# Pre-LayerNorm relational graph convolution with degree normalisation and residual scatter-add

A Trainium2 kernel in raw Bass, and a series of changes to it. Each change is traced through the code, then its result is given.

The 25000 edges are cut into 196 tiles of 128, four tiles to a group, and each engine walks the 49 groups through `groups` with two alternating buffers. The tensor engine transposes the edge tables, counts source degrees with one-hot matmuls, forms per-edge basis coefficients from one-hot edge types, multiplies the normalised rows by the bases and adds up messages that share a source inside a group. GpSimd gathers rows of `x` and entries of the degree table, then scatter-adds the group sums into `out`, which the sync queue has filled with `x`. The vector and scalar engines do the layer norm, the inverse roots, the coefficient-weighted sums and the PSUM copies. Every order between engines, and most orders inside one, rests on hand-written semaphore counts.

## The reference

~~~python
import numpy as np
import jax
import jax.numpy as jnp
def _softmax(x, axis=-1):
    return jax.nn.softmax(x, axis=axis)
def _gelu(x):
    return jax.nn.gelu(x, approximate=True)
def _silu(x):
    return jax.nn.silu(x)
def _sigmoid(x):
    return jax.nn.sigmoid(x)
def _layernorm(x, axis=-1, eps=1e-05):
    m = jnp.mean(x, axis=axis, keepdims=True)
    v = jnp.var(x, axis=axis, keepdims=True)
    return (x - m) / jnp.sqrt(v + eps)
def _scatter_add(tgt, idx, src, axis=0):
    return tgt.at[idx].add(src)
def _segment_sum(src, seg, n):
    return jax.ops.segment_sum(src, seg, n)
kernel_name = 'mk_gnn_preln_d1_gnn_r64_054b67'
def setup_inputs(seed: int=0):
    np.random.seed(seed)
    _w = jnp.asarray
    def _rec_inputs():
        import jax
        import jax.numpy as jnp
        _gk = jax.random.key(seed)
        x = -0.0005207 + 1.001 * jax.random.normal(jax.random.fold_in(_gk, 1), (100000, 128), jnp.float32)
        src = jax.random.randint(jax.random.fold_in(_gk, 2), (25000,), 0, 100000, jnp.int32)
        dst = jnp.minimum((100000 * jax.random.uniform(jax.random.fold_in(_gk, 3), (25000,)) ** 2.0).astype(jnp.int32), 99999)
        _o = jnp.argsort(dst, stable=True)
        src = src[_o]
        dst = dst[_o]
        edge_type_50 = jax.random.randint(jax.random.fold_in(_gk, 12), (25000,), 0, 50, jnp.int32)
        return (x, src, dst, edge_type_50)
    x, src, dst, edge_type_50 = _rec_inputs()
    def _L0_gnn_setup():
        import jax, jax.numpy as jnp
        import numpy as np
        N_ENT = 256
        N_REL = 50
        D = 128
        B = 4
        E = 4096
        key = jax.random.key(seed)
        k1, k2, k3, k4, k5, k6 = jax.random.split(key, 6)
        x = jax.random.normal(k1, (N_ENT, D), dtype=jnp.float32)
        bases = jax.random.normal(k2, (B, D, D), dtype=jnp.float32) * 0.05
        comps = jax.random.normal(k3, (N_REL, B), dtype=jnp.float32)
        alpha = jax.random.normal(k4, (N_REL, 1), dtype=jnp.float32)
        edge_index = jax.random.randint(k5, (2, E), 0, N_ENT, dtype=jnp.int64)
        edge_type = jax.random.randint(k6, (E,), 0, N_REL, dtype=jnp.int64)
        return {'x': x, 'bases': bases, 'comps': comps, 'alpha': alpha, 'edge_index': edge_index, 'edge_type': edge_type}
    _L0_gnn_all = _L0_gnn_setup()
    _L0_gnn_in = {k: v for k, v in _L0_gnn_all.items() if k in ('bases', 'comps', 'alpha')}
    del _L0_gnn_all
    return {'x': x, 'src': src, 'dst': dst, 'edge_type_50': edge_type_50, 'L0_gnn_bases': _L0_gnn_in['bases'], 'L0_gnn_comps': _L0_gnn_in['comps'], 'L0_gnn_alpha': _L0_gnn_in['alpha']}
def reference(x, src, dst, edge_type_50, L0_gnn_bases, L0_gnn_comps, L0_gnn_alpha):
    import jax
    import jax.numpy as jnp
    def _L0_gnn_ref(x, bases, comps, alpha, edge_index, edge_type):
        import jax, jax.numpy as jnp
        import numpy as np
        N_ENT = 256
        N_REL = 50
        D = 128
        B = 4
        E = 4096
        n = x.shape[0]
        row, col = (edge_index[0], edge_index[1])
        ones = jnp.ones(row.shape, x.dtype)
        deg = jax.ops.segment_sum(ones, row, num_segments=n)
        deg_inv = jnp.where(deg > 0, jax.lax.rsqrt(jnp.maximum(deg, 1.0)), 0.0)
        norm = deg_inv[row] * deg_inv[col]
        h_j = x[col]
        c_e = comps[edge_type]
        hj_b = c_e[:, :, None] * h_j[:, None, :]
        msg = jnp.einsum('ebd,bdf->ef', hj_b, bases)
        msg = msg * alpha[edge_type] * norm[:, None]
        out = jax.ops.segment_sum(msg, row, num_segments=n)
        return out
    edge_index = jnp.stack([src, dst])
    h = jnp.maximum(_layernorm(x, axis=-1), 0.0)
    x = x + _L0_gnn_ref(h, L0_gnn_bases, L0_gnn_comps, L0_gnn_alpha, edge_index, edge_type_50)
    return x
_drawn_inputs = setup_inputs
def setup_inputs(seed=0):
    import zlib
    import numpy as np
    out = dict(_drawn_inputs(seed))
    spreads = {}
    factors = {}
    for name, (base, spread) in spreads.items():
        noise = np.random.default_rng([zlib.crc32(name.encode()), seed]).standard_normal(out[name].shape)
        drawn = base * np.exp(spread * noise) if base else spread * noise
        out[name] = jnp.asarray(drawn.astype(out[name].dtype))
    for name, factor in factors.items():
        out[name] = (out[name] * factor).astype(out[name].dtype)
    return out
~~~

## The kernel

This version passes the check below.

~~~python
from contextlib import ExitStack
import concourse.bass as bass
from concourse import mybir
ALU = mybir.AluOpType
ACT = mybir.ActivationFunctionType
F32 = mybir.dt.float32
F16 = mybir.dt.float16
I32 = mybir.dt.int32
P = 128
GROUP = 4
EPS = 1e-5
def padded_rows(nodes):
    return -(-(nodes + GROUP * P + 1) // P) * P
def build(nc, x, src, dst, edge_type, bases, comps, alpha, out):
    N, D = x.shape
    E = src.shape[0]
    R, B = comps.shape
    TILES = -(-E // P)
    GROUPS = TILES // GROUP
    HALF = TILES // 2
    assert D == P and TILES == GROUPS * GROUP and TILES == 2 * HALF and HALF <= P and GROUPS % 2 == 1
    LAST_ROWS = E // P - HALF
    LAST_EDGES = E % P
    LAST_GROUP = E - (GROUPS - 1) * GROUP * P
    SPARE = N
    PAD_NODE = N + GROUP * P
    CHUNKS = 7
    CH = -(-(PAD_NODE // P + 1) // CHUNKS)
    CH += CH % 2
    HI = CHUNKS * CH
    BANK = 512
    TYPE_TILES = 7
    TYPE_STEPS = TILES // TYPE_TILES
    TYPE_EDGES = TYPE_TILES * P
    assert TYPE_STEPS * TYPE_TILES == TILES
    COPIES = 25
    COPY_ROWS = N // COPIES
    assert COPY_ROWS * COPIES == N
    degree_dram = nc.dram_tensor("degree_table", (HI * P, 1), F32, kind="Internal").ap()
    with ExitStack() as ctx:
        def sb(name, shape, dt=F32):
            return ctx.enter_context(nc.sbuf_tensor(name, shape, dt))
        def sem(name):
            return ctx.enter_context(nc.semaphore(name))
        table_i = sb("table_i", [HALF, 4, P], I32)
        table_f = sb("table_f", [HALF, 4, P])
        src_f = sb("src_f", [P, TILES])
        src_i = sb("src_i", [P, TILES], I32)
        dst_i = sb("dst_i", [P, TILES], I32)
        part_i = sb("part_i", [P, 2, TILES], I32)
        lo_f = sb("lo_f", [P, TILES])
        hi_f = sb("hi_f", [P, TILES])
        src_less_spare = sb("src_less_spare", [P, TILES])
        iota_i = sb("iota_i", [P, HI], I32)
        iota_h = sb("iota_h", [P, HI], F16)
        ident = sb("ident", [P, P])
        later = sb("later", [P, GROUP * P])
        eps = sb("eps", [P, 1])
        type_id_i = sb("type_id_i", [P, 1], I32)
        type_id = sb("type_id", [P, 1])
        spare_i = sb("spare_i", [P, GROUP], I32)
        spare = sb("spare", [P, GROUP])
        comps_sb = sb("comps_sb", [R, B])
        alpha_sb = sb("alpha_sb", [R, 1])
        scaled_comps = sb("scaled_comps", [R, B])
        type_row = sb("type_row", [R, 2, TYPE_EDGES], I32)
        type_hot = sb("type_hot", [R, 2, TYPE_EDGES])
        coef = sb("coef", [P, TILES, B])
        lo_hot = sb("lo_hot", [P, 2, GROUP, P], F16)
        hi_hot = sb("hi_hot", [P, 2, GROUP, HI], F16)
        degree = sb("degree", [P, HI])
        degree_turned = sb("degree_turned", [CH, CHUNKS, P])
        gather_idx = sb("gather_idx", [P, 2, GROUP], I32)
        gathered = sb("gathered", [P, 2, GROUP, D])
        rows = sb("rows", [P, TILES, D])
        look_idx = sb("look_idx", [P, 2, GROUP], I32)
        looked = sb("looked", [P, 2, GROUP])
        edge_degree = sb("edge_degree", [P, 2, TILES])
        inv_root = sb("inv_root", [P, 2, TILES])
        root = sb("root", [P, 2, TILES])
        stats = sb("stats", [P, TILES, 6])
        gap = sb("gap", [P, TILES])
        var = sb("var", [P, TILES])
        rstd = sb("rstd", [P, TILES])
        shift = sb("shift", [P, TILES])
        bases_sb = sb("bases_sb", [D, B, D])
        h = sb("h", [P, 2, GROUP, D])
        h_turned = sb("h_turned", [D, 2, GROUP, P])
        part_sum = sb("part_sum", [P, 2, GROUP, D])
        src_row = sb("src_row", [P, 2, GROUP * P], I32)
        same = sb("same", [P, 2, GROUP, GROUP * P])
        copies = sb("copies", [P, 2, GROUP])
        keep = sb("keep", [P, 2, GROUP])
        scatter_idx = sb("scatter_idx", [P, 2, GROUP], I32)
        sums = gathered
        pst = ctx.enter_context(nc.psum_tensor("pst", [P, 8, BANK], F32))
        copied = sem("copied")
        tables_loaded = sem("tables_loaded")
        padded = sem("padded")
        weights_loaded = sem("weights_loaded")
        iota_ready = sem("iota_ready")
        ident_ready = sem("ident_ready")
        ident_cleared = sem("ident_cleared")
        dve_step = sem("dve_step")
        table_float = sem("table_float")
        table_turned = sem("table_turned")
        idx_ready = sem("idx_ready")
        hot_ready = sem("hot_ready")
        hot_used = sem("hot_used")
        degree_copied = sem("degree_copied")
        degree_turned_ps = sem("degree_turned_ps")
        degree_ready = sem("degree_ready")
        degree_stored = sem("degree_stored")
        type_loaded = [sem(f"type_loaded{b}") for b in range(2)]
        type_hot_ready = sem("type_hot_ready")
        coef_ps = sem("coef_ps")
        coef_copied = sem("coef_copied")
        idx_staged = sem("idx_staged")
        row_gathered = [sem(f"row_gathered{b}") for b in range(2)]
        rows_kept = sem("rows_kept")
        look_staged = sem("look_staged")
        look_done = [sem(f"look_done{b}") for b in range(2)]
        look_kept = sem("look_kept")
        stats_ready = sem("stats_ready")
        root_in = sem("root_in")
        root_done = sem("root_done")
        norm_ready = sem("norm_ready")
        h_ready = sem("h_ready")
        h_turned_ps = sem("h_turned_ps")
        h_turned_ready = sem("h_turned_ready")
        product_ready = sem("product_ready")
        first_part = sem("first_part")
        second_part = sem("second_part")
        third_part = sem("third_part")
        message_ready = sem("message_ready")
        src_row_loaded = [sem(f"src_row_loaded{b}") for b in range(2)]
        same_ready = sem("same_ready")
        keep_ready = sem("keep_ready")
        scatter_idx_ready = sem("scatter_idx_ready")
        sums_ps = sem("sums_ps")
        sums_ready = sem("sums_ready")
        scattered = sem("scattered")
        pool_turn = sem("pool_turn")
        def groups(body, eng):
            body(0, 0)
            body(1, 1)
            with eng.Fori(0, GROUPS - 6, 2) as k:
                body(k + 2, 0)
                body(k + 3, 1)
            body(GROUPS - 3, 0)
            body(GROUPS - 2, 1)
            body(GROUPS - 1, 0)
        block = ctx.enter_context(nc.Block())
        @block.sync
        def _(sp):
            def load_table(slot, array):
                sp.dma_start(table_i[:, slot, :], array[0:HALF * P].rearrange("(t p) -> t p", p=P)) \
                    .then_inc(tables_loaded, 16)
                full = (HALF + LAST_ROWS) * P
                sp.dma_start(table_i[0:LAST_ROWS, slot + 1, :],
                             array[HALF * P:full].rearrange("(t p) -> t p", p=P)).then_inc(tables_loaded, 16)
                sp.dma_start(table_i[LAST_ROWS:LAST_ROWS + 1, slot + 1, 0:LAST_EDGES],
                             array[full:E].rearrange("(t p) -> t p", t=1)).then_inc(tables_loaded, 16)
            sp.wait_ge(padded, 3)
            load_table(0, dst)
            load_table(2, src)
            sp.dma_start(comps_sb[:], comps).then_inc(weights_loaded, 16)
            sp.dma_start(alpha_sb[:], alpha).then_inc(weights_loaded, 16)
            sp.dma_start(bases_sb[:], bases.rearrange("b d f -> d b f")).then_inc(weights_loaded, 16)
            for i in range(COPIES):
                a = i * COPY_ROWS
                sp.dma_start(out[a:a + COPY_ROWS, :].rearrange("(a b) d -> a (b d)", a=16),
                             x[a:a + COPY_ROWS, :].rearrange("(a b) d -> a (b d)", a=16)).then_inc(copied, 16)
            extra = out.shape[0] - N
            sp.dma_start(out[N:N + extra, :], x[0:extra, :]).then_inc(copied, 16)
            sp.wait_ge(degree_ready, CHUNKS)
            sp.dma_start(degree_dram.rearrange("(c r l) o -> r c (l o)", c=CHUNKS, l=P), degree_turned[:]) \
                .then_inc(degree_stored, 16)
            def load_src_row(i, b):
                last = isinstance(i, int) and i == GROUPS - 1
                if not (isinstance(i, int) and i < 2):
                    sp.wait_ge(same_ready, GROUP * (i - 1))
                n = LAST_GROUP if last else GROUP * P
                sp.dma_start(src_row[:, b, 0:n],
                             src[bass.ds(i * (GROUP * P), n)].rearrange("(o e) -> o e", o=1).to_broadcast([P, n])) \
                    .then_inc(src_row_loaded[b], 16)
            groups(load_src_row, sp)
            sp.wait_ge(copied, 16 * (COPIES + 1))
            sp.wait_ge(degree_stored, 16)
            sp.wait_ge(scattered, 16 * TILES)
        @block.gpsimd
        def _(pool):
            pool.iota(iota_i[:], [[1, HI]], base=0, channel_multiplier=0).then_inc(iota_ready, 1)
            pool.iota(type_id_i[:], [[0, 1]], base=0, channel_multiplier=1).then_inc(iota_ready, 1)
            pool.iota(spare_i[:], [[P, GROUP]], base=SPARE, channel_multiplier=1).then_inc(iota_ready, 1)
            pool.memset(ident[:], 0.0).then_inc(ident_cleared, 1)
            pool.memset(later[:], 1.0).then_inc(ident_cleared, 1)
            pool.wait_ge(ident_cleared, 2)
            pool.affine_select(out=ident[:], in_=ident[:], compare_op=ALU.not_equal, fill=1.0, base=0,
                               pattern=[[-1, P]], channel_multiplier=1).then_inc(ident_ready, 1)
            pool.affine_select(out=later[:, 0:P], in_=later[:, 0:P], compare_op=ALU.is_ge, fill=0.0, base=0,
                               pattern=[[1, P]], channel_multiplier=-1).then_inc(ident_ready, 1)
            pool.wait_ge(idx_ready, 1)
            def gather_rows(i, b):
                if not (isinstance(i, int) and i < 2):
                    pool.wait_ge(rows_kept, i - 1)
                pool.tensor_copy(gather_idx[:, b, :], dst_i[:, bass.ds(i * GROUP, GROUP)]).then_inc(idx_staged, 1)
                pool.wait_ge(idx_staged, i + 1)
                pool.sem_inc(pool_turn)
                for j in range(GROUP):
                    pool.indirect_dma_start(gathered[:, b, j, :], None, x,
                                            bass.IndirectOffsetOnAxis(ap=gather_idx[:, b, j:j + 1], axis=0)) \
                        .then_inc(row_gathered[b], 16)
            groups(gather_rows, pool)
            pool.wait_ge(degree_stored, 16)
            for side, index in enumerate((dst_i, src_i)):
                if side:
                    pool.wait_ge(idx_ready, 2)
                def look_up(i, b, side=side, index=index):
                    done = side * GROUPS
                    if not (isinstance(i, int) and done + i < 2):
                        pool.wait_ge(look_kept, done + i - 1)
                    q = (b + side) % 2
                    pool.tensor_copy(look_idx[:, q, :], index[:, bass.ds(i * GROUP, GROUP)]) \
                        .then_inc(look_staged, 1)
                    pool.wait_ge(look_staged, done + i + 1)
                    pool.sem_inc(pool_turn)
                    for j in range(GROUP):
                        pool.indirect_dma_start(looked[:, q, j:j + 1], None, degree_dram,
                                                bass.IndirectOffsetOnAxis(ap=look_idx[:, q, j:j + 1], axis=0)) \
                            .then_inc(look_done[q], 16)
                groups(look_up, pool)
            pool.wait_ge(copied, 16 * (COPIES + 1))
            def scatter(i, b):
                pool.wait_ge(scatter_idx_ready, i + 1)
                pool.wait_ge(sums_ready, GROUP * (i + 1))
                if not (isinstance(i, int) and i == 0):
                    pool.wait_ge(scattered, 16 * GROUP * i)
                pool.sem_inc(pool_turn)
                for j in range(GROUP):
                    pool.indirect_dma_start(out, bass.IndirectOffsetOnAxis(ap=scatter_idx[:, b, j:j + 1], axis=0),
                                            sums[:, b, j, :], None, bounds_check=out.shape[0] - 1,
                                            oob_is_err=True, compute_op=ALU.add).then_inc(scattered, 16)
            groups(scatter, pool)
        @block.vector
        def _(dve):
            steps = [0]
            def step(ins):
                steps[0] += 1
                ins.then_inc(dve_step, 1)
                dve.wait_ge(dve_step, steps[0])
            dve.memset(table_i[:, 1, :], 0).then_inc(padded, 1)
            dve.memset(table_i[:, 3, :], PAD_NODE).then_inc(padded, 1)
            dve.memset(eps[:], EPS).then_inc(padded, 1)
            dve.wait_ge(iota_ready, 3)
            dve.tensor_copy(iota_h[:], iota_i[:])
            dve.tensor_copy(type_id[:], type_id_i[:])
            step(dve.tensor_copy(spare[:], spare_i[:]))
            dve.wait_ge(tables_loaded, 16 * 6)
            dve.tensor_copy(table_f[:], table_i[:]).then_inc(table_float, 1)
            dve.wait_ge(table_turned, 1)
            turned = pst[:, 2, 0:4 * HALF].rearrange("p (k t) -> p k t", k=4)
            dve.tensor_copy(dst_i[:].rearrange("p (k t) -> p k t", k=2), turned[:, 0:2, :]).then_inc(idx_ready, 1)
            step(dve.tensor_copy(src_i[:].rearrange("p (k t) -> p k t", k=2), turned[:, 2:4, :]))
            step(dve.tensor_copy(src_f[:].rearrange("p (k t) -> p k t", k=2), turned[:, 2:4, :]))
            step(dve.tensor_scalar(part_i[:, 0, :], src_i[:], P.bit_length() - 1, None, ALU.logical_shift_right))
            step(dve.tensor_scalar(part_i[:, 1, :], src_i[:], P - 1, None, ALU.bitwise_and))
            dve.tensor_copy(hi_f[:], part_i[:, 0, :])
            step(dve.tensor_copy(lo_f[:], part_i[:, 1, :]))
            step(dve.tensor_tensor(src_less_spare[:].rearrange("p (g j) -> p g j", j=GROUP),
                                   src_f[:].rearrange("p (g j) -> p g j", j=GROUP),
                                   spare[:].rearrange("p (g j) -> p g j", g=1).to_broadcast([P, GROUPS, GROUP]),
                                   ALU.subtract))
            dve.nop().then_inc(idx_ready, 1)
            def hots(i, b):
                if not (isinstance(i, int) and i < 2):
                    dve.wait_ge(hot_used, GROUP * (i - 1))
                for j in range(GROUP):
                    t = i * GROUP + j
                    dve.tensor_scalar(lo_hot[:, b, j, :], iota_h[:, 0:P], lo_f[:, bass.ds(t, 1)], None,
                                      ALU.is_equal)
                    dve.tensor_scalar(hi_hot[:, b, j, :], iota_h[:], hi_f[:, bass.ds(t, 1)], None,
                                      ALU.is_equal).then_inc(hot_ready, 1)
            groups(hots, dve)
            dve.wait_ge(hot_used, TILES)
            dve.tensor_copy(degree[:, 0:BANK], pst[:, 0, :]).then_inc(degree_copied, 1)
            dve.tensor_copy(degree[:, BANK:HI], pst[:, 1, 0:HI - BANK]).then_inc(degree_copied, 1)
            for c in range(CHUNKS):
                dve.wait_ge(degree_turned_ps, min(c - c % 4 + 4, CHUNKS))
                dve.tensor_copy(degree_turned[:, c, :], pst[0:CH, 3 + c // 4, (c % 4) * P:(c % 4 + 1) * P]) \
                    .then_inc(degree_ready, 1)
            dve.wait_ge(weights_loaded, 16 * 3)
            step(dve.tensor_scalar(scaled_comps[:], comps_sb[:], alpha_sb[:, 0:1], None, ALU.mult))
            for s in range(TYPE_STEPS):
                b = s % 2
                dve.wait_ge(type_loaded[b], 16 * (s // 2 + 1))
                if s >= 2:
                    dve.wait_ge(coef_ps, s - 1)
                dve.tensor_scalar(type_hot[:, b, :], type_row[:, b, :], type_id[0:R, 0:1], None, ALU.is_equal) \
                    .then_inc(type_hot_ready, 1)
                if s >= 1:
                    copy_coef = s - 1
                    dve.wait_ge(coef_ps, copy_coef + 1)
                    dve.tensor_copy(coef[:, copy_coef * TYPE_TILES:s * TYPE_TILES, :],
                                    pst[:, 5 + copy_coef % 2, 0:TYPE_TILES * B]
                                    .rearrange("p (t b) -> p t b", b=B)).then_inc(coef_copied, 1)
            dve.wait_ge(coef_ps, TYPE_STEPS)
            step(dve.tensor_copy(coef[:, (TYPE_STEPS - 1) * TYPE_TILES:, :],
                                 pst[:, 5 + (TYPE_STEPS - 1) % 2, 0:TYPE_TILES * B]
                                 .rearrange("p (t b) -> p t b", b=B)))
            def row_stats(i, b):
                dve.wait_ge(rows_kept, i + 1)
                for j in range(GROUP):
                    t = i * GROUP + j
                    last = dve.bn_stats(stats[:, bass.ds(t, 1), :].rearrange("p a s -> p (a s)"),
                                        rows[:, bass.ds(t, 1), :].rearrange("p a d -> p (a d)"))
                last.then_inc(stats_ready, 1)
            groups(row_stats, dve)
            dve.wait_ge(stats_ready, GROUPS)
            mean0, spread0, mean1, spread1 = (stats[:, :, k] for k in (1, 2, 4, 5))
            step(dve.tensor_tensor(gap[:], mean0, mean1, ALU.subtract))
            step(dve.tensor_tensor(gap[:], gap[:], gap[:], ALU.mult))
            step(dve.tensor_tensor(var[:], spread0, spread1, ALU.add))
            step(dve.scalar_tensor_tensor(out=var[:], in0=gap[:], scalar=D / 4, in1=var[:], op0=ALU.mult,
                                          op1=ALU.add))
            step(dve.tensor_tensor(shift[:], mean0, mean1, ALU.add))
            dve.nop().then_inc(root_in, 1)
            dve.wait_ge(root_done, 1)
            step(dve.reciprocal(rstd[:], rstd[:]))
            step(dve.scalar_tensor_tensor(out=shift[:], in0=shift[:], scalar=-0.5, in1=rstd[:], op0=ALU.mult,
                                          op1=ALU.mult))
            dve.nop().then_inc(norm_ready, 1)
            def inverse_root(side):
                d = edge_degree[:, side, :]
                dve.wait_ge(look_kept, (side + 1) * GROUPS)
                step(dve.tensor_scalar(inv_root[:, side, :], d, 1.0, None, ALU.max))
                dve.nop().then_inc(root_in, 1)
                dve.wait_ge(root_done, 2 + side)
                step(dve.reciprocal(root[:, side, :], root[:, side, :]))
                step(dve.scalar_tensor_tensor(out=inv_root[:, side, :], in0=d, scalar=1.0, in1=root[:, side, :],
                                              op0=ALU.min, op1=ALU.mult))
            inverse_root(0)
            step(dve.tensor_tensor(coef[:], coef[:],
                                   inv_root[:, 0, :].rearrange("p (t o) -> p t o", o=1)
                                   .to_broadcast([P, TILES, B]), ALU.mult))
            dve.nop().then_inc(norm_ready, 1)
            def messages(i, b):
                for j in range(GROUP):
                    t = i * GROUP + j
                    u = pst[:, 4 + j, :].rearrange("p (b f) -> p b f", b=B)
                    c = coef[:, bass.ds(t, 1), :].rearrange("p a b -> p (a b)")
                    dve.wait_ge(first_part, t + 1)
                    dve.scalar_tensor_tensor(out=part_sum[:, b, j, :], in0=u[:, 1, :], scalar=c[:, 1:2],
                                             in1=part_sum[:, b, j, :], op0=ALU.mult, op1=ALU.add) \
                        .then_inc(second_part, 1)
                for j in range(GROUP):
                    t = i * GROUP + j
                    u = pst[:, 4 + j, :].rearrange("p (b f) -> p b f", b=B)
                    c = coef[:, bass.ds(t, 1), :].rearrange("p a b -> p (a b)")
                    dve.wait_ge(second_part, t + 1)
                    dve.scalar_tensor_tensor(out=part_sum[:, b, j, :], in0=u[:, 2, :], scalar=c[:, 2:3],
                                             in1=part_sum[:, b, j, :], op0=ALU.mult, op1=ALU.add) \
                        .then_inc(third_part, 1)
                for j in range(GROUP):
                    t = i * GROUP + j
                    u = pst[:, 4 + j, :].rearrange("p (b f) -> p b f", b=B)
                    c = coef[:, bass.ds(t, 1), :].rearrange("p a b -> p (a b)")
                    dve.wait_ge(third_part, t + 1)
                    dve.scalar_tensor_tensor(out=rows[:, bass.ds(t, 1), :].rearrange("p a d -> p (a d)"),
                                             in0=u[:, 3, :], scalar=c[:, 3:4],
                                             in1=part_sum[:, b, j, :], op0=ALU.mult, op1=ALU.add) \
                        .then_inc(message_ready, 1)
            groups(messages, dve)
            inverse_root(1)
            dve.nop().then_inc(norm_ready, 1)
            def same_src(i, b):
                if isinstance(i, int) and i == GROUPS - 1:
                    dve.wait_ge(same_ready, GROUP * (GROUPS - 2))
                    dve.memset(src_row[:, b, LAST_GROUP:], PAD_NODE).then_inc(padded, 1)
                    dve.wait_ge(padded, 4)
                dve.wait_ge(src_row_loaded[b], 16 * ((i - b) // 2 + 1) if isinstance(i, int) else
                            (i - b) * 8 + 16)
                if not (isinstance(i, int) and i < 2):
                    dve.wait_ge(sums_ps, i - 1)
                    dve.wait_ge(scattered, 16 * GROUP * (i - 1))
                for j in range(GROUP):
                    t = i * GROUP + j
                    w = (GROUP - j) * P
                    dve.scalar_tensor_tensor(out=same[:, b, j, 0:w], in0=src_row[:, b, j * P:],
                                             scalar=src_f[:, bass.ds(t, 1)], in1=later[:, 0:w],
                                             op0=ALU.is_equal, op1=ALU.mult,
                                             accum_out=copies[:, b, j:j + 1]).then_inc(same_ready, 1)
                dve.wait_ge(same_ready, GROUP * (i + 1))
                dve.scalar_tensor_tensor(out=keep[:, b, :], in0=copies[:, b, :], scalar=1.0,
                                         in1=src_less_spare[:, bass.ds(i * GROUP, GROUP)], op0=ALU.is_equal,
                                         op1=ALU.mult).then_inc(keep_ready, 1)
                dve.wait_ge(keep_ready, i + 1)
                dve.tensor_tensor(scatter_idx[:, b, :], keep[:, b, :], spare[:], ALU.add) \
                    .then_inc(scatter_idx_ready, 1)
            groups(same_src, dve)
        @block.scalar
        def _(act):
            def load_types(s):
                if s >= 2:
                    act.wait_ge(type_hot_ready, s - 1)
                n = min(TYPE_EDGES, E - s * TYPE_EDGES)
                act.dma_start(type_row[:, s % 2, 0:n],
                              edge_type[s * TYPE_EDGES:s * TYPE_EDGES + n].rearrange("(o e) -> o e", o=1)
                              .to_broadcast([R, n])).then_inc(type_loaded[s % 2], 16)
            load_types(0)
            load_types(1)
            def keep_rows(i, b):
                act.wait_ge(row_gathered[b], (i - b) * (8 * GROUP) + 16 * GROUP)
                act.activation(rows[:, bass.ds(i * GROUP, GROUP), :].rearrange("p t d -> p (t d)"),
                               gathered[:, b, :, :].rearrange("p t d -> p (t d)"), ACT.Copy) \
                    .then_inc(rows_kept, 1)
            groups(keep_rows, act)
            for s in range(2, TYPE_STEPS):
                load_types(s)
            act.wait_ge(root_in, 1)
            act.activation(rstd[:], var[:], ACT.Sqrt, bias=eps[:, 0:1], scale=1.0 / D).then_inc(root_done, 1)
            def keep_degrees(side):
                def keep_looked(i, b):
                    q = (b + side) % 2
                    before = (i - b) * (8 * GROUP) + 16 * GROUP
                    if side:
                        before = before + 16 * GROUP * ((GROUPS + 1) // 2 if q == 0 else GROUPS // 2)
                    act.wait_ge(look_done[q], before)
                    act.activation(edge_degree[:, side, bass.ds(i * GROUP, GROUP)], looked[:, q, :], ACT.Copy) \
                        .then_inc(look_kept, 1)
                groups(keep_looked, act)
                act.wait_ge(root_in, 2 + side)
                act.activation(root[:, side, :], inv_root[:, side, :], ACT.Sqrt).then_inc(root_done, 1)
            keep_degrees(0)
            def relu(i, b):
                if not (isinstance(i, int) and i < 2):
                    act.wait_ge(h_turned_ps, i - 1)
                for j in range(GROUP):
                    t = i * GROUP + j
                    last = act.activation(h[:, b, j, :], rows[:, bass.ds(t, 1), :].rearrange("p a d -> p (a d)"),
                                          ACT.Relu, bias=shift[:, bass.ds(t, 1)], scale=rstd[:, bass.ds(t, 1)])
                last.then_inc(h_ready, 1)
            def keep_turned(i, b):
                act.wait_ge(h_turned_ps, i + 1)
                if not (isinstance(i, int) and i < 2):
                    act.wait_ge(product_ready, GROUP * (i - 1))
                act.activation(h_turned[:, b, :, :].rearrange("p t e -> p (t e)"), pst[:, 2 + b, :], ACT.Copy) \
                    .then_inc(h_turned_ready, 1)
            def first(i, b, j):
                t = i * GROUP + j
                act.wait_ge(product_ready, t + 1)
                if not (isinstance(i, int) and i < 2):
                    act.wait_ge(message_ready, GROUP * (i - 1))
                act.activation(part_sum[:, b, j, :], pst[:, 4 + j, 0:D], ACT.Copy,
                               scale=coef[:, bass.ds(t, 1), :].rearrange("p a b -> p (a b)")[:, 0:1]) \
                    .then_inc(first_part, 1)
            act.wait_ge(norm_ready, 2)
            relu(0, 0)
            relu(1, 1)
            keep_turned(0, 0)
            def transform(i, b):
                first(i, b, 0)
                first(i, b, 1)
                if not (isinstance(i, int) and i + 1 >= GROUPS):
                    keep_turned(i + 1, 1 - b)
                if not (isinstance(i, int) and i + 2 >= GROUPS):
                    relu(i + 2, b)
                first(i, b, 2)
                first(i, b, 3)
            groups(transform, act)
            keep_degrees(1)
            act.wait_ge(norm_ready, 3)
            def scale_sums(i, b):
                act.wait_ge(sums_ps, i + 1)
                if not (isinstance(i, int) and i < 2):
                    act.wait_ge(scattered, 16 * GROUP * (i - 1))
                for j in range(GROUP):
                    act.activation(sums[:, b, j, :], pst[:, b, j * P:(j + 1) * P], ACT.Copy,
                                   scale=inv_root[:, 1, bass.ds(i * GROUP + j, 1)]).then_inc(sums_ready, 1)
            groups(scale_sums, act)
        @block.tensor
        def _(pe):
            pe.wait_ge(ident_ready, 2)
            pe.wait_ge(table_float, 1)
            for k in range(4):
                last = pe.transpose(pst[:, 2, k * HALF:(k + 1) * HALF], table_f[:, k, :], ident[0:HALF, 0:HALF])
            last.then_inc(table_turned, 1)
            def histogram(i, b):
                for j in range(GROUP):
                    t = i * GROUP + j
                    start = isinstance(i, int) and i == 0 and j == 0
                    stop = isinstance(i, int) and i == GROUPS - 1 and j == GROUP - 1
                    pe.wait_ge(hot_ready, t + 1)
                    pe.matmul(pst[:, 0, :], lo_hot[:, b, j, :], hi_hot[:, b, j, 0:BANK], start=start, stop=stop)
                    pe.matmul(pst[:, 1, 0:HI - BANK], lo_hot[:, b, j, :], hi_hot[:, b, j, BANK:HI],
                              start=start, stop=stop).then_inc(hot_used, 1)
            groups(histogram, pe)
            pe.wait_ge(degree_copied, 2)
            for c in range(CHUNKS):
                pe.transpose(pst[0:CH, 3 + c // 4, (c % 4) * P:(c % 4 + 1) * P], degree[:, c * CH:(c + 1) * CH],
                             ident[:]).then_inc(degree_turned_ps, 1)
            for s in range(TYPE_STEPS):
                b = s % 2
                pe.wait_ge(type_hot_ready, s + 1)
                if s >= 2:
                    pe.wait_ge(coef_copied, s - 1)
                for k in range(TYPE_TILES):
                    last = pe.matmul(pst[:, 5 + b, k * B:(k + 1) * B],
                                     type_hot[:, b, k * P:(k + 1) * P], scaled_comps[:], start=True, stop=True)
                last.then_inc(coef_ps, 1)
            def turn(i, b):
                pe.wait_ge(h_ready, i + 1)
                if not (isinstance(i, int) and i < 2):
                    pe.wait_ge(h_turned_ready, i - 1)
                for j in range(GROUP):
                    last = pe.transpose(pst[:, 2 + b, j * P:(j + 1) * P], h[:, b, j, :], ident[:])
                last.then_inc(h_turned_ps, 1)
            def multiply(i, b):
                if not (isinstance(i, int) and i + 1 >= GROUPS):
                    turn(i + 1, 1 - b)
                pe.wait_ge(h_turned_ready, i + 1)
                for j in range(GROUP):
                    if not (isinstance(i, int) and i < 1):
                        pe.wait_ge(message_ready, (i - 1) * GROUP + j + 1)
                    pe.matmul(pst[:, 4 + j, :], h_turned[:, b, j, :], bases_sb[:].rearrange("d b f -> d (b f)"),
                              start=True, stop=True).then_inc(product_ready, 1)
            turn(0, 0)
            groups(multiply, pe)
            pe.wait_ge(message_ready, TILES)
            def add_same(i, b):
                pe.wait_ge(same_ready, GROUP * (i + 1))
                if not (isinstance(i, int) and i < 2):
                    pe.wait_ge(sums_ready, GROUP * (i - 1))
                for t in range(GROUP):
                    for s in range(t + 1):
                        last = pe.matmul(pst[:, b, t * P:(t + 1) * P], same[:, b, s, (t - s) * P:(t - s + 1) * P],
                                         rows[:, bass.ds(i * GROUP + s, 1), :].rearrange("p a d -> p (a d)"),
                                         start=(s == 0), stop=(s == t))
                last.then_inc(sums_ps, 1)
            groups(add_same, pe)
_INS = ['x', 'src', 'dst', 'edge_type_50', 'L0_gnn_bases', 'L0_gnn_comps', 'L0_gnn_alpha']
def kernel(**inputs):
    import numpy as _np
    import concourse.bacc as _bacc
    from concourse import mybir as _mybir
    from concourse.bass_utils import run_bass_kernel_spmd as _run
    nc = _bacc.Bacc("TRN2", target_bir_lowering=False, num_devices=1)
    arrays, args = {}, []
    for name in _INS:
        a = _np.ascontiguousarray(inputs[name])
        arrays[f"in_{name}_dram"] = a
        args.append(nc.dram_tensor(f"in_{name}_dram", a.shape, _mybir.dt.from_np(a.dtype), kind="ExternalInput").ap())
    nodes, width = inputs["x"].shape
    args.append(nc.dram_tensor("out_dram", (padded_rows(nodes), width), _mybir.dt.float32,
                               kind="ExternalOutput").ap())
    build(nc, *args)
    r = _run(nc, [arrays], core_ids=[0])
    return r.results[0]["out_dram"][:nodes]
~~~

## The check

Each version is built for the chip and then run in the instruction-level simulator with its race detector on. The run must end, and the outputs must be finite and agree with the reference within bounds. A version can fail by a data race (a PSUM bank conflict among them), a semaphore race, a deadlock, NaN or inf, wrong values, a read of memory that it has not written, or a refusal by the build. The simulator fills memory that was never written with NaN and refuses most reads of bytes that still belong to an earlier tile.

## Change 1, to the kernel above

~~~diff
--- before.py
+++ after.py
@@ -143,11 +143,9 @@
         pool_turn = sem("pool_turn")
         def groups(body, eng):
             body(0, 0)
-            body(1, 1)
-            with eng.Fori(0, GROUPS - 6, 2) as k:
+            with eng.Fori(0, GROUPS - 4, 2) as k:
+                body(k + 1, 1)
                 body(k + 2, 0)
-                body(k + 3, 1)
-            body(GROUPS - 3, 0)
             body(GROUPS - 2, 1)
             body(GROUPS - 1, 0)
         block = ctx.enter_context(nc.Block())
@@ -184,7 +182,12 @@
                 sp.dma_start(src_row[:, b, 0:n],
                              src[bass.ds(i * (GROUP * P), n)].rearrange("(o e) -> o e", o=1).to_broadcast([P, n])) \
                     .then_inc(src_row_loaded[b], 16)
-            groups(load_src_row, sp)
+            load_src_row(0, 0)
+            load_src_row(1, 1)
+            with sp.Fori(0, GROUPS - 4, 2) as k:
+                load_src_row(k + 2, 0)
+                load_src_row(k + 3, 1)
+            load_src_row(GROUPS - 1, 0)
             sp.wait_ge(copied, 16 * (COPIES + 1))
             sp.wait_ge(degree_stored, 16)
             sp.wait_ge(scattered, 16 * TILES)
@@ -302,7 +305,7 @@
                     copy_coef = s - 1
                     dve.wait_ge(coef_ps, copy_coef + 1)
                     dve.tensor_copy(coef[:, copy_coef * TYPE_TILES:s * TYPE_TILES, :],
-                                    pst[:, 5 + copy_coef % 2, 0:TYPE_TILES * B]
+                                    pst[:, 2, (copy_coef % 2) * 64:(copy_coef % 2) * 64 + TYPE_TILES * B]
                                     .rearrange("p (t b) -> p t b", b=B)).then_inc(coef_copied, 1)
             dve.wait_ge(coef_ps, TYPE_STEPS)
             step(dve.tensor_copy(coef[:, (TYPE_STEPS - 1) * TYPE_TILES:, :],
~~~

The change moves group 1 into the `Fori` of `groups`, gives `load_src_row` its own loop, and has the in-loop `coef` copies read bank 2 of `pst`. Two things are to be checked: whether group 1's waits stay correct with a loop-valued `i`, and whether each in-loop `coef` copy reads the bank and columns that its step's matmuls wrote.

Group 1 now enters as `k + 1` with k = 0, so its guards of the form `isinstance(i, int) and i < 2` no longer skip. The added waits ask for multiples of `i - 1`, which is 0 for `hot_used`, `rows_kept`, `sums_ps` and the others, and a count of 0 holds at once. The loop form `(i - b) * 8 + 16` in `same_src` gives 16, equal to the integer form. `Fori(0, GROUPS - 4, 2)` has 23 trips and covers groups 1 to 46 with matching parity, so this place holds.

The type matmuls still write `pst[:, 5 + b, k * B:(k + 1) * B]`, banks 5 and 6. The in-loop copies now read bank 2, columns 0 to 27 or 64 to 91. That bank holds the table transposes, whose columns 0 to 97 are `dst` of tiles 0 to 97. The data is written, and `coef_copied` still counts 27, so every wait is met.

Copies 0 to 26 thus fill `coef` for tiles 0 to 188 with destination node ids, and the messages of those tiles are scaled by them.

Verdict: it gives wrong values.

Result: the version gave wrong values.

~~~text
output 0 (100000, 128): relative error 1.802e+03 (under 2e-2 is asked for); farthest at (15327, 39): 72043.578125 for -1.3413960933685303
~~~

## Change 2, to the kernel above

~~~diff
--- before.py
+++ after.py
@@ -121,7 +121,6 @@
         look_staged = sem("look_staged")
         look_done = [sem(f"look_done{b}") for b in range(2)]
         look_kept = sem("look_kept")
-        stats_ready = sem("stats_ready")
         root_in = sem("root_in")
         root_done = sem("root_done")
         norm_ready = sem("norm_ready")
@@ -143,11 +142,9 @@
         pool_turn = sem("pool_turn")
         def groups(body, eng):
             body(0, 0)
-            body(1, 1)
-            with eng.Fori(0, GROUPS - 6, 2) as k:
+            with eng.Fori(0, GROUPS - 4, 2) as k:
+                body(k + 1, 1)
                 body(k + 2, 0)
-                body(k + 3, 1)
-            body(GROUPS - 3, 0)
             body(GROUPS - 2, 1)
             body(GROUPS - 1, 0)
         block = ctx.enter_context(nc.Block())
@@ -184,7 +181,12 @@
                 sp.dma_start(src_row[:, b, 0:n],
                              src[bass.ds(i * (GROUP * P), n)].rearrange("(o e) -> o e", o=1).to_broadcast([P, n])) \
                     .then_inc(src_row_loaded[b], 16)
-            groups(load_src_row, sp)
+            load_src_row(0, 0)
+            load_src_row(1, 1)
+            with sp.Fori(0, GROUPS - 4, 2) as k:
+                load_src_row(k + 2, 0)
+                load_src_row(k + 3, 1)
+            load_src_row(GROUPS - 1, 0)
             sp.wait_ge(copied, 16 * (COPIES + 1))
             sp.wait_ge(degree_stored, 16)
             sp.wait_ge(scattered, 16 * TILES)
@@ -314,9 +316,9 @@
                     t = i * GROUP + j
                     last = dve.bn_stats(stats[:, bass.ds(t, 1), :].rearrange("p a s -> p (a s)"),
                                         rows[:, bass.ds(t, 1), :].rearrange("p a d -> p (a d)"))
-                last.then_inc(stats_ready, 1)
+                return last
             groups(row_stats, dve)
-            dve.wait_ge(stats_ready, GROUPS)
+            step(dve.nop())
             mean0, spread0, mean1, spread1 = (stats[:, :, k] for k in (1, 2, 4, 5))
             step(dve.tensor_tensor(gap[:], mean0, mean1, ALU.subtract))
             step(dve.tensor_tensor(gap[:], gap[:], gap[:], ALU.mult))
~~~

The change moves group 1 into the `Fori` of `groups`, gives `load_src_row` its own loop, and replaces `stats_ready` with a stepped `dve.nop()`. Two things are to be checked: whether the `dve_step` wait on that nop guarantees that every `bn_stats` write to `stats` has landed before `gap` is computed, and whether both loops visit every group once with matching buffers.

`row_stats` issues 196 `bn_stats`, four per group, and none carries an increment any more: `return last` hands back an instruction that `groups` discards. The first writes tile 0 of `stats` behind `rows_kept >= 1`. Nine `step` calls precede the loop, the ninth on the final `coef` copy, and `step(dve.nop())` is the tenth. `gap` then reads `mean0` and `mean1` over all 196 tiles after `dve_step >= 10`. The Trainium skill's PSUM page calls a nop a sequencer instruction whose increment fires once earlier instructions are dispatched, not completed. The tenth count thus proves completion only through the ninth step, and tile 0's `bn_stats` is the first unordered writer. The VectorE page adds that same-engine order does not make a read after write safe, so a chip is exposed too, at tile 195 just ahead.

The loops are not at fault: `groups` takes 0, 1 to 46, 47 and 48, and `load_src_row` takes 0, 1, 2 to 47 and 48, each with buffer parity equal to group parity.

The subtraction reads `stats` with no completion signal from its writers.

Verdict: it fails with a data race.

Result: the version failed with a data race.

~~~text
RaceCondition: Single-core race (core 0)
READ(stats) without proper synchronization with prior op WRITE(stats) which is DVE instruction #474, but this READ is only synchronized with DVE instructions through #473.
Prior Instruction I-870 : DVE BNStats wait:S[rows_kept]>=1 out=[dt.float32@stats_set:[[1176, 128], [1, 6]]] in=[dt.float32@rows_set:[[25088, 128], [1, 128]]] 
Current Instruction I-1021 : DVE TensorTensor wait:S[dve_step]>=10 out=[dt.float32@gap_set:[[196, 128], [1, 196]]] in=[dt.float32@stats_set+1:[[1176, 128], [6, 196]], dt.float32@stats_set+4:[[1176, 128], [6, 196]]] op=AluOpType.subtract  update:S[dve_step]++1
~~~

## Change 3, to the kernel above

~~~diff
--- before.py
+++ after.py
@@ -143,11 +143,9 @@
         pool_turn = sem("pool_turn")
         def groups(body, eng):
             body(0, 0)
-            body(1, 1)
-            with eng.Fori(0, GROUPS - 6, 2) as k:
+            with eng.Fori(0, GROUPS - 4, 2) as k:
+                body(k + 1, 1)
                 body(k + 2, 0)
-                body(k + 3, 1)
-            body(GROUPS - 3, 0)
             body(GROUPS - 2, 1)
             body(GROUPS - 1, 0)
         block = ctx.enter_context(nc.Block())
@@ -184,7 +182,12 @@
                 sp.dma_start(src_row[:, b, 0:n],
                              src[bass.ds(i * (GROUP * P), n)].rearrange("(o e) -> o e", o=1).to_broadcast([P, n])) \
                     .then_inc(src_row_loaded[b], 16)
-            groups(load_src_row, sp)
+            load_src_row(0, 0)
+            load_src_row(1, 1)
+            with sp.Fori(0, GROUPS - 4, 2) as k:
+                load_src_row(k + 2, 0)
+                load_src_row(k + 3, 1)
+            load_src_row(GROUPS - 1, 0)
             sp.wait_ge(copied, 16 * (COPIES + 1))
             sp.wait_ge(degree_stored, 16)
             sp.wait_ge(scattered, 16 * TILES)
@@ -223,15 +226,15 @@
                     q = (b + side) % 2
                     pool.tensor_copy(look_idx[:, q, :], index[:, bass.ds(i * GROUP, GROUP)]) \
                         .then_inc(look_staged, 1)
+                    pool.wait_ge(degree_stored, 16)
                     pool.wait_ge(look_staged, done + i + 1)
-                    pool.sem_inc(pool_turn)
                     for j in range(GROUP):
                         pool.indirect_dma_start(looked[:, q, j:j + 1], None, degree_dram,
                                                 bass.IndirectOffsetOnAxis(ap=look_idx[:, q, j:j + 1], axis=0)) \
                             .then_inc(look_done[q], 16)
                 groups(look_up, pool)
-            pool.wait_ge(copied, 16 * (COPIES + 1))
             def scatter(i, b):
+                pool.wait_ge(copied, 16 * (COPIES + 1))
                 pool.wait_ge(scatter_idx_ready, i + 1)
                 pool.wait_ge(sums_ready, GROUP * (i + 1))
                 if not (isinstance(i, int) and i == 0):
~~~

The change moves group 1 into the `Fori` of `groups`, gives `load_src_row` its own loop, replaces `look_up`'s `pool_turn` increment with a `degree_stored` wait, and moves the `copied` wait into `scatter`. Two things are to be checked: whether group 1's waits stay correct with a loop-valued `i`, and whether `look_up`'s indirect DMAs start only after `look_idx` has been written.

Group 1 arrives as `k + 1` with k = 0, so the waits its integer guard used to skip are now emitted. They ask for multiples of `i - 1`, which is 0, and pass at once. The expressions that count loads also match: `row_gathered[b]` needs `(i - b) * (8 * GROUP) + 16 * GROUP` = 64, and `src_row_loaded[b]` needs `(i - b) * 8 + 16` = 16. The 23 trips cover groups 1 to 46, and `load_src_row` covers 0, 1, 2 to 47 and 48 with the same parities.

In `look_up` the `tensor_copy` into `look_idx` carries `look_staged`, one count per group. `pool.wait_ge(look_staged, done + i + 1)` still stands before the four DMAs, so each starts after its own copy has completed. The inner `degree_stored` wait repeats one already met before the sides, and no `wait_ge` names `pool_turn`. Slot reuse is held by `look_kept >= done + i - 1`: the scalar engine has then consumed the group two earlier.

The `copied` wait inside `scatter` asks for 416 from 26 DMAs, ahead of every accumulation.

Verdict: it passes the check.

Result: the version passed the check.

## Change 4, on top of change 3

~~~diff
--- before.py
+++ after.py
@@ -226,15 +226,15 @@
                     q = (b + side) % 2
                     pool.tensor_copy(look_idx[:, q, :], index[:, bass.ds(i * GROUP, GROUP)]) \
                         .then_inc(look_staged, 1)
-                    pool.wait_ge(degree_stored, 16)
                     pool.wait_ge(look_staged, done + i + 1)
+                    pool.sem_inc(pool_turn)
                     for j in range(GROUP):
                         pool.indirect_dma_start(looked[:, q, j:j + 1], None, degree_dram,
                                                 bass.IndirectOffsetOnAxis(ap=look_idx[:, q, j:j + 1], axis=0)) \
                             .then_inc(look_done[q], 16)
                 groups(look_up, pool)
+            pool.wait_ge(copied, 16 * (COPIES + 1))
             def scatter(i, b):
-                pool.wait_ge(copied, 16 * (COPIES + 1))
                 pool.wait_ge(scatter_idx_ready, i + 1)
                 pool.wait_ge(sums_ready, GROUP * (i + 1))
                 if not (isinstance(i, int) and i == 0):
~~~

The change restores the `pool_turn` increment in `look_up`, drops its inner `degree_stored` wait, and moves the `copied` wait from `scatter` to before its groups. Two things are to be checked: whether the single `degree_stored` wait before both sides orders every read of `degree_dram`, and whether the single `copied` wait orders every accumulation into `out` after the copy from `x`.

`degree_stored` receives 16 from one DMA on the sync queue, which fills all 7 * 114 * 128 = 102144 rows of `degree_dram` after `degree_ready` reaches 7. `pool.wait_ge(degree_stored, 16)` stands after `groups(gather_rows, pool)` and before the `for side` loop. All 392 lookup DMAs, 49 groups of four on two sides, follow it in the Pool stream, and the largest index, `PAD_NODE` = 100512, lies inside the table. A semaphore count once reached stays reached here, so the dropped inner wait ordered nothing more. Each DMA still follows `look_staged >= done + i + 1`, and the restored `pool_turn` increment feeds a semaphore that no `wait_ge` names.

`copied` collects 16 from each of 25 copies of 4000 rows and from the one that fills the 608 extra rows, 416 in total. `pool.wait_ge(copied, 16 * (COPIES + 1))` asks for exactly 416, so every transfer has landed. It stands before `groups(scatter, pool)`, ahead of the first accumulation, and the other 195 follow in the same stream.

Verdict: it passes the check.

Result: the version passed the check.

## Change 5, on top of change 4

~~~diff
--- before.py
+++ after.py
@@ -143,9 +143,11 @@
         pool_turn = sem("pool_turn")
         def groups(body, eng):
             body(0, 0)
-            with eng.Fori(0, GROUPS - 4, 2) as k:
-                body(k + 1, 1)
+            body(1, 1)
+            with eng.Fori(0, GROUPS - 6, 2) as k:
                 body(k + 2, 0)
+                body(k + 3, 1)
+            body(GROUPS - 3, 0)
             body(GROUPS - 2, 1)
             body(GROUPS - 1, 0)
         block = ctx.enter_context(nc.Block())
@@ -208,8 +210,8 @@
                 if not (isinstance(i, int) and i < 2):
                     pool.wait_ge(rows_kept, i - 1)
                 pool.tensor_copy(gather_idx[:, b, :], dst_i[:, bass.ds(i * GROUP, GROUP)]).then_inc(idx_staged, 1)
+                pool.wait_ge(idx_ready, 1)
                 pool.wait_ge(idx_staged, i + 1)
-                pool.sem_inc(pool_turn)
                 for j in range(GROUP):
                     pool.indirect_dma_start(gathered[:, b, j, :], None, x,
                                             bass.IndirectOffsetOnAxis(ap=gather_idx[:, b, j:j + 1], axis=0)) \
~~~

The change returns `groups` to its earlier split, and in `gather_rows` replaces the `pool_turn` increment with an `idx_ready` wait placed before the `idx_staged` wait. Two things are to be checked: whether `groups` and `load_src_row`'s separate loop visit the same groups with the same buffers, and whether each gather DMA starts only after its `gather_idx` copy has landed.

`groups` now takes 0 and 1, then `Fori(0, GROUPS - 6, 2)` with 22 trips for groups 2 to 45, then 46, 47 and 48. `load_src_row` keeps its own loop: 0, 1, 23 trips for 2 to 47, then 48. Even groups use buffer 0 in both and odd groups buffer 1. The loads give `src_row_loaded[0]` 25 * 16 = 400 and `src_row_loaded[1]` 24 * 16 = 384. `same_src` asks for 384 at groups 46 and 47 and 400 at 48, so the two splits agree.

In `gather_rows` the Pool `tensor_copy` reads `dst_i` after the outer `pool.wait_ge(idx_ready, 1)`, so the inner wait for the same count is already met. The copy carries `idx_staged`, one per group, and `pool.wait_ge(idx_staged, i + 1)` follows it directly before the four DMAs. The Trainium skill's GPSIMD page says that completion gates whatever waits on the instruction's semaphore, so `gather_idx` has landed in all partitions. Reuse of slot `b` stays behind `rows_kept >= i - 1`, and no `wait_ge` names `pool_turn`.

Verdict: it passes the check.

Result: the version passed the check.
